# Two transformer layers with token merging, masked attention and routed experts

A Trainium2 kernel in raw Bass, and a series of changes to it. Each change is traced through the code, then its result is given.

The kernel gives each engine its own instruction queue inside one `nc.Block()`, and every ordering between queues is a semaphore increment matched by a `wait` or `wait_ge`. The batch is processed two items at a time, and `t` picks the item within a pair. In attention, `scores` on PE fills two alternating score banks with four heads each. `greatest` on DVE then writes masked, negated scores to `probs` and their minima to `neg_max`, and `exponentials` on ACT turns `probs` into exponentials in place. `attend` on PE transposes `probs` through `turn_bank`, multiplies by `v` into `mix_bank`, and `normalise` divides by `exp_sum`; routing and expert phases follow through DRAM buffers.

## The inputs

The reference program's inputs, by name, type and shape:

~~~text
x: float32 [16, 256, 256]
L0_tok_conv_w: float32 [256, 256, 2]
L0_tok_conv_b: float32 [256]
L0_tok_ln_gamma: float32 [256]
L0_tok_ln_beta: float32 [256]
L0_attn_Wq: float32 [256, 256]
L0_attn_Wk: float32 [256, 256]
L0_attn_Wv: float32 [256, 256]
L0_attn_Wo: float32 [256, 256]
L0_ffn_router_w: float32 [256, 16]
L0_ffn_router_b: float32 [16]
L0_ffn_w_gate: float32 [16, 256, 352]
L0_ffn_w_up: float32 [16, 256, 352]
L0_ffn_w_down: float32 [16, 352, 256]
L0_ffn_sw_gate: float32 [256, 352]
L0_ffn_sw_up: float32 [256, 352]
L0_ffn_sw_down: float32 [352, 256]
L1_attn_w_qkv: float32 [256, 768]
L1_attn_w_out: float32 [256, 256]
L1_ffn_gate_w: float32 [256, 64]
L1_ffn_gate_b: float32 [64]
L1_ffn_w1: float32 [64, 256, 1024]
L1_ffn_b1: float32 [64, 1024]
L1_ffn_w2: float32 [64, 1024, 256]
L1_ffn_b2: float32 [64, 256]
~~~

## The kernel

This version passes the check below. Parts that the changes do not touch are left out, as marked.

~~~python
from contextlib import ExitStack
import concourse.bass as bass
from concourse import mybir
F32 = mybir.dt.float32
BF16 = mybir.dt.bfloat16
I32 = mybir.dt.int32
U32 = mybir.dt.uint32
ALU = mybir.AluOpType
ACT = mybir.ActivationFunctionType
AX = mybir.AxisListType
P = 128
D = 256
DC = D // P
HEADS = 16
HD = D // HEADS
WINDOW = 64
EPS = 1e-5
BANK = 512
SCALE = HD ** -0.5
HEADS_PER_BANK = BANK // P
SBANKS = HEADS // HEADS_PER_BANK
MASKED = -1e30
SKIP = 1 << 20
GATHER_SUM_EPS = 1e-9
def wait(eng, sem, count):
    if not isinstance(count, int) or count > 0:
        eng.wait_ge(sem, count)
def settle(eng, i):
    if not isinstance(i, int):
        eng.nop(nofuse=True)
class Chain:
    def __init__(self, eng, sem, call, steps):
        self.eng, self.sem, self.base, self.steps, self.n = eng, sem, call * steps, steps, 0
    def link(self, instruction):
        instruction.then_inc(self.sem, 1)
        self.n += 1
        self.eng.wait_ge(self.sem, self.base + self.n)
    def end(self):
        assert self.n == self.steps, (self.n, self.steps)
def loop(eng, count, body):
    body(0, True, count == 1)
    if count > 2:
        with eng.Fori(1, count - 1) as i:
            body(i, False, False)
    if count > 1:
        body(count - 1, False, True)
def loop_from(eng, start, count, body):
    body(start, False, False)
    with eng.Fori(start + 1, count - 1) as i:
        body(i, False, False)
    body(count - 1, False, True)
def over(ap, axis, shape):
    return ap.unsqueeze(axis).to_broadcast(shape)
def build(nc, a, out):
    B, TOK, _ = a["x"].shape
    S = TOK // 2
    PAIRS = B // 2
    NE0, _, F0 = a["L0_ffn_w_gate"].shape
    NE1, _, F1 = a["L1_ffn_w1"].shape
    K0, K1 = 2, 3
    N = B * S
    C0 = -(-5 * N * K0 // (4 * NE0))
    C1 = 128
    FT = [(j * P, min(P, F0 - j * P)) for j in range(-(-F0 // P))]
    CT = [(j * P, min(P, C0 - j * P)) for j in range(-(-C0 // P))]
    NFT, NCT = len(FT), len(CT)
    J1 = F1 // P
    assert S == P and C1 == P and B % 2 == 0 and NFT == 3 and NCT == 3
    ctx = ExitStack()
    with ctx:
        def sb(name, shape, dt=F32):
            return ctx.enter_context(nc.sbuf_tensor(name, shape, dt))
        def sem(name):
            return ctx.enter_context(nc.semaphore(name))
        rows0 = nc.dram_tensor("rows0", [NE0 * C0, D], F32, kind="Internal").ap()
        y0 = nc.dram_tensor("y0", [NE0 * C0, D], F32, kind="Internal").ap()
        rows1 = nc.dram_tensor("rows1", [NE1 * C1, D], F32, kind="Internal").ap()
        y1 = nc.dram_tensor("y1", [NE1 * C1, D], F32, kind="Internal").ap()
        bank = [ctx.enter_context(nc.psum_tensor(f"bank{n}", [P, BANK], F32)) for n in range(8)]
# ... lines 80 to 163 left out
        def part(n):
            at[0] += n
            assert at[0] <= RING1 * SLOT1
            return arena[:, at[0] - n:at[0]]
# ... lines 168 to 174 left out
        hidT = [hidden[:, u * NFT * C0:(u + 1) * NFT * C0].rearrange("p (j n) -> p j n", j=NFT) for u in range(2)]
        silu = [part(BANK) for _ in range(3)]
        shT = hidden[:, 0:NFT * BANK].rearrange("p (j n) -> p j n", j=NFT)
        yrows = [part(NCT * D).rearrange("p (s d) -> p s d", s=NCT) for _ in range(2)]
        w1_sb = [arena[:, s * SLOT1:s * SLOT1 + DC * F1].rearrange("p (c f) -> p c f", c=DC) for s in range(RING1)]
        w2_sb = [arena[:, s * SLOT1 + DC * F1:(s + 1) * SLOT1].rearrange("p (j d) -> p j d", j=J1) for s in range(RING1)]
        dhidT = probs
        flat = probsT[:, :, :].rearrange("p b n -> p (b n)")
        drows = flat[:, 0:RING1 * D].rearrange("p (u d) -> p u d", u=RING1)
        drowsT = flat[:, RING1 * D:(RING1 + 2) * D].rearrange("p (u c n) -> p u c n", u=2, c=DC)
        dy = flat[:, (RING1 + 2) * D:(RING1 + 4) * D].rearrange("p (u d) -> p u d", u=2)
        stage = probs[:, :, :, :].rearrange("p a b c -> p (a b c)")
        conv_raw = stage[:, 0:2 * 2 * D].rearrange("p (m f) -> p m f", m=2)
        w_raw = stage[:, 4 * D:12 * D].rearrange("p (w m d) -> p w m d", w=4, m=2)
        b1_raw = stage[0:NE1, 12 * D:12 * D + F1]
        raw_in, dense_in, router_in, fill0, fill1 = (
            sem("raw_in"), sem("dense_in"), sem("router_in"), sem("fill0"), sem("fill1"))
        const_p, const_d, prep_full, prep_free = sem("const_p"), sem("const_d"), sem("prep_full"), sem("prep_free")
        class Layer:
            pass
        layers = []
        for n in range(2):
            L = Layer()
            L.n = n
            for name in ("x_loaded", "x_summed", "score_full", "max_done", "exp_done", "turn_full", "turned",
                         "pv_done", "inv_done", "mix_done", "back_full", "back_free", "scattered",
                         "tok_biased", "tok_steps", "tok_normed", "tok_scaled", "h_ready", "normed_ready",
                         "ffn_ready", "residual", "to_exp", "from_exp", "route_steps", "chosen_ready",
                         "slot_steps", "scatter_ready", "gates_ready", "index_ready", "gathered", "add_steps",
                         "running_zero", "input_added"):
                vars(L)[name] = sem(f"{name}_{n}")
            L.stat_steps = [sem(f"stat_steps_{n}{w}") for w in range(3)]
            L.moments_ready = [sem(f"moments_ready_{n}{w}") for w in range(3)]
            L.eps_added = [sem(f"eps_added_{n}{w}") for w in range(3)]
            L.rstd_ready = [sem(f"rstd_ready_{n}{w}") for w in range(3)]
            L.front_full = [sem(f"front_full_{n}{b}") for b in range(2)]
            L.front_free = [sem(f"front_free_{n}{b}") for b in range(2)]
            L.NF = 8 if n == 0 else 4
            L.KF = L.NF - 4
            L.NB = 5 if n == 0 else 7
            L.E, L.K, L.C = (NE0, K0, C0) if n == 0 else (NE1, K1, C1)
            L.mask = mask0 if n == 0 else mask1
            L.rows, L.y = (rows0, y0) if n == 0 else (rows1, y1)
            L.rw, L.rb = (router0, rb0) if n == 0 else (router1, rb1)
            if n == 0:
                L.w = [lambda c, o, w=w: wT0[:, w, c, o] for w in range(4)]
            else:
                L.w = [lambda c, o, w=w: w_qkv[:, c, w * D + o.start:w * D + o.stop] for w in range(3)]
                L.w.append(lambda c, o: w_out[:, c, o])
            layers.append(L)
        L0, L1 = layers
        sh_gu, sh_silu, sh_hid, sh_y, sh_add = (sem(s) for s in ("sh_gu", "sh_silu", "sh_hid", "sh_y", "sh_add"))
        ew_in = [sem(f"ew_in{s}") for s in range(2)]
        er_in = [sem(f"er_in{s}") for s in range(2)]
        ey_out = [sem(f"ey_out{s}") for s in range(2)]
# ... lines 230 to 239 left out
        FILLS = (NE0 * C0 * D // (P * 2048), NE1 * C1 * D // (P * 2048))
        def front(L, i, k):
            return k % 2, i * (L.NF // 2) + k // 2
        L0.fill, L1.fill = fill0, fill1
        GU = (2, 4, 0)
        ROUTER_LOADS = 9 + NFT
        ROUTE_STEPS, SLOT_STEPS = (14, 10), (5, 8)
        def head(b, j):
            return 8 * (j // 2) + 2 * b + j % 2
        def later(i, u):
            return (i + 1, u - RING1) if u >= RING1 else (i, u)
        block = ctx.enter_context(nc.Block())
        @block.sync
        def _(sp):
            x_rows = a["x"].rearrange("b (t k) d -> b t (k d)", k=2)
            def load_x(i, first):
                if not first:
                    for k in range(2):
                        b, n = front(L0, i - 1, k)
                        wait(sp, L0.front_full[b], n + 1)
                    wait(sp, L0.x_summed, i)
                sp.dma_start(x_in[:, :, :], x_rows[bass.ts(i, 2)].rearrange("b t f -> t b f")).then_inc(L0.x_loaded, 16)
            sp.dma_start(conv_raw, a["L0_tok_conv_w"].rearrange("(m o) i k -> o m (i k)", m=2)).then_inc(raw_in, 16)
            load_x(0, True)
# ... lines 264 to 266 left out
            def shared_row(dst, src):
                sp.dma_start(dst, src.rearrange("(a n) -> a n", a=1).to_broadcast([P, src.shape[0]])).then_inc(dense_in, 16)
# ... lines 269 to 271 left out
            def whole(dst, src):
                sp.dma_start(dst, src).then_inc(router_in, 16)
# ... lines 274 to 296 left out
            def load_rows(e, u, first):
                if not first:
                    wait(sp, ex_full, e - 1)
                s = er_in[u % 2]
                sp.dma_start(erows[u % 2][:, 0:full, :], rows0[bass.ds(e * C0, full * P)].rearrange("(s p) d -> p s d", p=P)).then_inc(s, 16)
                sp.dma_start(erows[u % 2][0:C0 - full * P, full, :], rows0[bass.ds(e * C0 + full * P, C0 - full * P)]).then_inc(s, 16)
            def store_y(e, u):
                wait(sp, e_yfree, (e + 1) * NCT)
                s = ey_out[u % 2]
                sp.dma_start(y0[bass.ds(e * C0, full * P)].rearrange("(s p) d -> p s d", p=P), yrows[u % 2][:, 0:full, :]).then_inc(s, 16)
                sp.dma_start(y0[bass.ds(e * C0 + full * P, C0 - full * P)], yrows[u % 2][0:C0 - full * P, full, :]).then_inc(s, 16)
            load_weights(0, 0, True)
            load_weights(1, 1, True)
            loop(sp, PAIRS, lambda i, first, last: None if first else load_x(i, False))
            sp.wait_ge(L0.scattered, 16 * 2 * K0 * PAIRS)
            load_rows(0, 0, True)
            load_rows(1, 1, True)
            def experts_b(i, first, last):
                for u in range(2):
                    e = 2 * i + u
                    if not last:
                        load_rows(e + 2, u, False)
                        load_weights(e + 2, u, False)
                    store_y(e, u)
# ... lines 321 to 323 left out
            def load_dw(e, u, first):
                if not first:
                    wait(sp, dy_full, e - RING1 + 1)
                sp.dma_start(w1_sb[u], a["L1_ffn_w1"][bass.ds(e, 1)].rearrange("a (p c) f -> p (a c) f", c=DC)).then_inc(dw_in[u], 16)
                sp.dma_start(w2_sb[u], a["L1_ffn_w2"][bass.ds(e, 1)].rearrange("a (p j) d -> p (a j) d", j=J1)).then_inc(dw_in[u], 16)
            def load_dr(e, u, first):
                if not first:
                    wait(sp, dx_full, e - RING1 + 1)
                sp.dma_start(drows[:, u, :], rows1[bass.ds(e * C1, C1)]).then_inc(dr_in[u], 16)
# ... lines 333 to 346 left out
            def result(i, first, last):
                for t in range(2):
                    wait(sp, out_ready, 2 * i + t + 1)
                    sp.dma_start(out[bass.ds(2 * i + t, 1)].rearrange("b p d -> p b d"), h[:, bass.ds(2 * i + t, 1), :]).then_inc(out_done[t], 16)
# ... lines 351 to 354 left out
        def _(pool):
# ... lines 356 to 377 left out
            def ln_scale(L, w, i):
                wait(pool, L.moments_ready[w], i + 1)
                settle(pool, i)
                g.tensor_scalar(var_eps[:, w, :], moments[:, w, :, 1], EPS, None, ALU.add).then_inc(L.eps_added[w], 1)
                pool.wait_ge(L.eps_added[w], i + 1)
                g.tensor_tensor(rstd[:, w, :], var_eps[:, w, :], half_neg[:, :], ALU.pow).then_inc(L.rstd_ready[w], 1)
            def sum_x(i):
                wait(pool, L0.x_loaded, 16 * (i + 1))
                wait(pool, L0.tok_biased, 2 * i)
                g.tensor_tensor(x_sum[:, :, :], x_in[:, :, 0:D], x_in[:, :, D:2 * D], ALU.add).then_inc(L0.x_summed, 1)
# ... lines 388 to 405 left out
            def gather(i):
                wait(pool, L1.index_ready, i + 1)
                settle(pool, i)
                for t in range(2):
                    for k in range(K0):
                        g.indirect_dma_start(gathered[:, t, k, :], None, y0,
                                             bass.IndirectOffsetOnAxis(ap=pair_i[:, k, t:t + 1], axis=0)).then_inc(L1.gathered, 16)
            def add_input(i):
                wait(pool, L0.ffn_ready, i + 1)
                hp = h[:, bass.ts(i, 2), :]
                g.tensor_tensor(hp, hp, ffn_in[:, :, :], ALU.add).then_inc(L0.input_added, 1)
            def front0(i, first):
                sum_x(i)
                ln_scale(L0, 2, i)
                affine(i, first)
                ln_scale(L0, 0, i)
# ... lines 422 to 457 left out
        def _(pe):
# ... lines 459 to 468 left out
            def prep_out(col, n=P):
                return front_bank[prep[0] % 2][:, col:col + n]
# ... lines 471 to 478 left out
            def front_job(L, i, k):
                b, n = front(L, i, k)
                wait(pe, L.front_free[b], n)
                return front_bank[b], L.front_full[b]
            def turn_x(i):
                wait(pe, L0.x_loaded, 16 * (i + 1))
                for t in range(2):
                    bk, full = front_job(L0, i, t)
# ... lines 487 to 489 left out
            def conv(i):
                for t in range(2):
                    wait(pe, L0.front_free[t], i * (L0.NF // 2) + 1)
                    bk, full = front_job(L0, i, 2 + t)
                    for c in range(2 * DC):
                        last = pe.matmul(bk[:, 0:D], xT[:, t, c, :], conv_wT[:, c, :], start=c == 0, stop=c == 2 * DC - 1)
                    last.then_inc(full, 1)
            def turn_normed(L, i):
                wait(pe, L.normed_ready, i + 1)
                bk, full = front_job(L, i, L.KF)
                for c in range(DC):
# ... lines 501 to 503 left out
            def project(L, i):
                b, n = front(L, i, L.KF)
                wait(pe, L.front_free[b], n + 1)
                for w in range(2):
                    bk, full = front_job(L, i, L.KF + 1 + w)
                    for m in range(DC):
                        for c in range(DC):
                            last = pe.matmul(bk[:, m * D:(m + 1) * D], L.w[w](c, slice(m * P, (m + 1) * P)),
                                             normedT[:, c, :], start=c == 0, stop=c == DC - 1)
                    last.then_inc(full, 1)
                bk, full = front_job(L, i, L.KF + 3)
                for t in range(2):
                    for c in range(DC):
                        last = pe.matmul(bk[:, t * D:(t + 1) * D], normedT[:, c, t * P:(t + 1) * P],
                                         L.w[2](c, slice(0, D)), start=c == 0, stop=c == DC - 1)
                last.then_inc(full, 1)
            def scores(L, i, t):
                if t == 0:
                    for k in (1, 2):
                        b, n = front(L, i, L.KF + k)
                        wait(pe, L.front_free[b], n + 1)
                for b in range(SBANKS):
                    wait(pe, L.max_done, 8 * i + 4 * t + b - 1)
                    row = 32 * b
                    for m in range(DC):
                        last = pe.matmul(score_bank[b % 2][:, 2 * m * P:2 * (m + 1) * P], qT[row:row + 32, m, t, :],
                                         kT[row:row + 32, m, t, :, :], start=True, stop=True)
                    last.then_inc(L.score_full, 1)
            def attend(L, i, t):
                def values(b):
                    n = 8 * i + 4 * t + b
                    wait(pe, L.turned, n + 1)
                    if b == 0:
                        fb, fn = front(L, i, L.KF + 3)
                        wait(pe, L.front_free[fb], fn + 1)
                        wait(pe, L.mix_done, 2 * i + t - 1)
                    for j in range(HEADS_PER_BANK):
                        hd = head(b, j)
                        last = pe.matmul(mix_bank[:, t * D + hd * HD:t * D + (hd + 1) * HD],
                                         probsT[:, b, j * P:(j + 1) * P], v[:, t, hd * HD:(hd + 1) * HD],
                                         start=True, stop=True)
                    last.then_inc(L.pv_done, 1)
                for b in range(SBANKS):
                    n = 8 * i + 4 * t + b
                    wait(pe, L.exp_done, n + 1)
                    wait(pe, L.turned, n - 1)
                    for j in range(HEADS_PER_BANK):
                        last = pe.transpose(turn_bank[b % 2][:, j * P:(j + 1) * P], probs[:, t, head(b, j), :], ident[:, :])
                    last.then_inc(L.turn_full, 1)
                    if b >= 1:
                        values(b - 1)
                values(SBANKS - 1)
            def back_job(L, i, k):
                wait(pe, L.back_free, i * L.NB + k)
            def turn_mixed(L, i):
                wait(pe, L.mix_done, 2 * i + 2)
                back_job(L, i, 0)
                for c in range(DC):
                    for t in range(2):
                        last = pe.transpose(back_bank[:, (2 * c + t) * P:(2 * c + t + 1) * P], mixed[:, t, c * P:(c + 1) * P], ident[:, :])
                last.then_inc(L.back_full, 1)
            def project_out(L, i):
                back_job(L, i, 1)
                for t in range(2):
                    for c in range(DC):
                        last = pe.matmul(back_bank[:, t * D:(t + 1) * D], mixedT[:, c, t * P:(t + 1) * P],
                                         L.w[3](c, slice(0, D)), start=c == 0, stop=c == DC - 1)
                last.then_inc(L.back_full, 1)
            def route(L, i, first):
                wait(pe, L.ffn_ready, i + 1)
                back_job(L, i, 2)
                for c in range(DC):
                    for t in range(2):
                        last = pe.transpose(back_bank[:, (2 * c + t) * P:(2 * c + t + 1) * P], ffn_in[:, t, c * P:(c + 1) * P], ident[:, :])
                last.then_inc(L.back_full, 1)
                back_job(L, i, 3)
                for t in range(2):
                    for c in range(DC):
                        last = pe.matmul(back_bank[:, t * L.E:(t + 1) * L.E], ffn_inT[:, c, t * P:(t + 1) * P],
                                         L.rw[:, c, :], start=c == 0, stop=c == DC - 1)
                last.then_inc(L.back_full, 1)
            def count(L, i):
                wait(pe, L.chosen_ready, i + 1)
                back_job(L, i, 4)
                for t in range(2):
                    col = back_bank[:, t * L.E:(t + 1) * L.E]
                    pe.matmul(col, before[:, :], chosen[:, t, 0:L.E], start=True, stop=False)
                    last = pe.matmul(col, ones_b[:, :], earlier[:, t, 0:L.E], start=False, stop=True)
                last.then_inc(L.back_full, 1)
            def turn_gates(i):
                wait(pe, L1.gates_ready, i + 1)
                back_job(L1, i, 5)
                settle(pe, i)
                for t in range(2):
                    last = pe.transpose(back_bank[0:NE1, t * P:(t + 1) * P], gates_e[:, t, :], ident[:, :])
                last.then_inc(L1.back_full, 1)
            def gated_b2(i):
                back_job(L1, i, 6)
                for t in range(2):
                    last = pe.matmul(back_bank[:, t * D:(t + 1) * D], gates_eT[:, t * P:(t + 1) * P], b2[:, :], start=True, stop=True)
                last.then_inc(L1.back_full, 1)
            def pairs(L):
                def body(i, first, last):
                    scores(L, i, 0)
                    if not first:
                        route(L, i - 1, False)
                    scores(L, i, 1)
                    if not first:
                        count(L, i - 1)
                    if not last and L is L0:
                        turn_x(i + 1)
                        conv(i + 1)
                    attend(L, i, 0)
                    if not first and L is L1:
                        turn_gates(i - 1)
                    attend(L, i, 1)
                    if not first and L is L1:
                        gated_b2(i - 1)
                    turn_mixed(L, i)
                    if not last:
                        turn_normed(L, i + 1)
                    project_out(L, i)
                    if not last:
                        project(L, i + 1)
# ... lines 628 to 638 left out
            def banks_empty(L):
                pe.wait_ge(L.max_done, SBANKS * B)
                pe.wait_ge(L.turned, SBANKS * B)
                pe.wait_ge(L.mix_done, B)
                for b in range(2):
                    pe.wait_ge(L.front_free[b], PAIRS * L.NF // 2)
# ... lines 645 to 755 left out
        def _(act):
# ... lines 757 to 761 left out
            def from_front(L, i, k):
                b, n = front(L, i, k)
                wait(act, L.front_full[b], n + 1)
                return front_bank[b], L.front_free[b]
            def keep_xT(i):
                for t in range(2):
                    wait(act, L0.front_full[t], (i - 1) * (L0.NF // 2) + 2)
                for t in range(2):
                    bk, free = from_front(L0, i, t)
                    act.activation(xT[:, t, :, :], bk[:, :].rearrange("p (c n) -> p c n", n=P), ACT.Copy).then_inc(free, 1)
            def keep_normedT(L, i):
                b, n = front(L, i - 1, L.KF + 3)
                wait(act, L.front_full[b], n + 1)
                bk, free = from_front(L, i, L.KF)
                act.activation(normedT[:, :, :], bk[:, :].rearrange("p (c n) -> p c n", c=DC), ACT.Copy).then_inc(free, 1)
            def keep_qkv(L, i):
                wait(act, L.score_full, 8 * i)
                bk, free = from_front(L, i, L.KF + 1)
                act.activation(qT[:, :, :, :], bk[:, :].rearrange("p (m t n) -> p m t n", m=DC, t=2), ACT.Copy).then_inc(free, 1)
                bk, free = from_front(L, i, L.KF + 2)
                for r in range(2):
                    last = act.activation(kT[:, :, :, r, :], bk[:, :].rearrange("p (m t n) -> p m t n", m=DC, t=2),
                                          ACT.Copy, scale=parity[:, r:r + 1])
                last.then_inc(free, 1)
                wait(act, L.pv_done, 8 * i)
                bk, free = from_front(L, i, L.KF + 3)
                act.activation(v[:, :, :], bk[:, :].rearrange("p (t n) -> p t n", t=2), ACT.Copy).then_inc(free, 1)
            def exponentials(L, i, t):
                wait(act, L.mix_done, 2 * i + t - 1)
                for b in range(SBANKS):
                    wait(act, L.max_done, 8 * i + 4 * t + b + 1)
                    for j in range(HEADS_PER_BANK):
                        hd = head(b, j)
                        last = act.activation(probs[:, t, hd, :], probs[:, t, hd, :], ACT.Exp, scale=-1.0,
                                              bias=neg_max[:, t, hd:hd + 1], accum_out=exp_sum[:, t, hd:hd + 1])
                    last.then_inc(L.exp_done, 1)
            def from_back(L, i, k):
                wait(act, L.back_full, i * L.NB + k + 1)
            def keep_mixedT(L, i):
                from_back(L, i, 0)
                act.activation(mixedT[:, :, :], back_bank[:, :].rearrange("p (c n) -> p c n", c=DC), ACT.Copy).then_inc(L.back_free, 1)
            def keep_ffn_inT(L, i):
                from_back(L, i, 2)
                src = back_bank[:, :].rearrange("p (c n) -> p c n", c=DC)
                if L is L0:
                    act.activation(all_inT[:, :, bass.ts(i, 2 * P)], src, ACT.Copy)
                act.activation(ffn_inT[:, :, :], src, ACT.Copy).then_inc(L.back_free, 1)
            def router_exp(L, i):
                wait(act, L.to_exp, i + 1)
                n = L.E if L is L0 else L.K
                act.activation(gate_p[:, :, 0:n], shifted[:, :, 0:n], ACT.Exp).then_inc(L.from_exp, 1)
            def keep_gatesT(i):
                from_back(L1, i, 5)
                act.activation(gates_eT[:, :], back_bank[0:NE1, 0:2 * P], ACT.Copy).then_inc(L1.back_free, 1)
            def pairs(L):
                def body(i, first, last):
                    exponentials(L, i, 0)
                    if not first:
                        keep_ffn_inT(L, i - 1)
                        router_exp(L, i - 1)
                    exponentials(L, i, 1)
                    if not last and L is L0:
                        keep_xT(i + 1)
                    if not first and L is L1:
                        keep_gatesT(i - 1)
                    keep_mixedT(L, i)
                    if not last:
                        keep_normedT(L, i + 1)
                        keep_qkv(L, i + 1)
# ... lines 831 to 841 left out
            def shared_silu(q, first, last):
                for j, (f, m) in enumerate(FT):
                    wait(act, sh_gu, 3 * q + j + 1)
                    wait(act, sh_hid, 3 * q + j - 2)
                    act.activation(silu[j][0:m, :], bank[GU[j]][0:m, :], ACT.Silu).then_inc(sh_silu, 1)
# ... lines 847 to 870 left out
        def _(dve):
# ... lines 872 to 884 left out
            def ln_stats(L, w, i, src):
                settle(dve, i)
                for t in range(2):
                    last = dve.bn_stats(stats[:, w, t, :], src(t))
                last.then_inc(L.stat_steps[w], 1)
                wait(dve, L.stat_steps[w], i + 1)
                settle(dve, i)
                for t in range(2):
                    last = dve.bn_aggr(moments[:, w, t, :], stats[:, w, t, :])
                last.then_inc(L.moments_ready[w], 1)
            def ln_apply(L, w, i, src, dst, done):
                wait(dve, L.rstd_ready[w], i + 1)
                wait(dve, L.moments_ready[w], i + 1)
                for t in range(2):
                    last = dve.tensor_scalar(dst(t), src(t), moments[:, w, t, 0:1], rstd[:, w, t:t + 1],
                                             ALU.subtract, ALU.mult)
                last.then_inc(done, 1)
            def h_tile(i):
                return lambda t: h[:, bass.ds(2 * i + t, 1), :].rearrange("p a d -> p (a d)")
            def mix_tokens(i, first):
                wait(dve, L0.x_summed, i + 1)
                if first:
                    dve.wait_ge(dense_in, 48)
                for t in range(2):
                    b, n = front(L0, i, 2 + t)
                    wait(dve, L0.front_full[b], n + 1)
                    dve.scalar_tensor_tensor(out=tok[:, t, :], in0=x_sum[:, t, :], scalar=0.5, in1=front_bank[b][:, 0:D],
                                             op0=ALU.mult, op1=ALU.add).then_inc(L0.front_free[b], 1)
                for t in range(2):
                    b, n = front(L0, i, 2 + t)
                    wait(dve, L0.front_free[b], n + 1)
                    dve.tensor_tensor(tok[:, t, :], tok[:, t, :], conv_b[:, :], ALU.add).then_inc(L0.tok_biased, 1)
                wait(dve, L0.tok_biased, 2 * i + 2)
                ln_stats(L0, 2, i, lambda t: tok[:, t, :])
            def add_gathered(i):
                wait(dve, L1.gathered, 16 * 2 * K0 * (i + 1))
                for k in range(K0):
                    for t in range(2):
                        ht = h_tile(i)(t)
                        last = dve.scalar_tensor_tensor(out=ht, in0=gathered[:, t, k, :], scalar=pair_w[:, k, t:t + 1],
                                                        in1=ht, op0=ALU.mult, op1=ALU.add)
                    last.then_inc(L1.add_steps, 1)
                    wait(dve, L1.add_steps, K0 * i + k + 1)
            def pair_indices(i):
                dve.tensor_copy(pair_w[:, 0:K0, :], all_w[0][:, 0:K0, bass.ts(i, 2)])
                dve.tensor_copy(pair_i[:, 0:K0, :], all_i[0][:, 0:K0, bass.ts(i, 2)]).then_inc(L1.index_ready, 1)
                wait(dve, L1.index_ready, i + 1)
            def front_a(L, i, first):
                if L is L0:
                    mix_tokens(i, first)
                else:
                    add_gathered(i)
                    ln_stats(L1, 0, i, h_tile(i))
            def front_b(L, i, last):
                if L is L0:
                    ln_apply(L0, 2, i, lambda t: tok[:, t, :], lambda t: tok[:, t, :], L0.tok_normed)
                elif not last:
                    pair_indices(i + 1)
            def front_c(L, i):
                if L is L0:
                    wait(dve, L0.h_ready, i + 1)
                    ln_stats(L0, 0, i, h_tile(i))
            def front_d(L, i):
                b, n = front(L, i - 1, L.KF)
                wait(dve, L.front_full[b], n + 1)
                ln_apply(L, 0, i, h_tile(i), lambda t: normed[:, t, :], L.normed_ready)
            def greatest(L, i, t):
                wait(dve, L.turn_full, 8 * i + 4 * t - 4)
                for b in range(SBANKS):
                    wait(dve, L.score_full, 8 * i + 4 * t + b + 1)
                    settle(dve, i)
                    for j in range(HEADS_PER_BANK):
                        hd = head(b, j)
                        last = dve.tensor_tensor_reduce(probs[:, t, hd, :], score_bank[b % 2][:, j * P:(j + 1) * P],
                                                        L.mask[:, :], -1.0, 3e38, ALU.add, ALU.min,
                                                        neg_max[:, t, hd:hd + 1])
                    last.then_inc(L.max_done, 1)
            def keep_turned(L, i, t):
                for b in range(SBANKS):
                    n = 8 * i + 4 * t + b
                    wait(dve, L.turn_full, n + 1)
                    wait(dve, L.pv_done, n - 3)
                    dve.tensor_copy(probsT[:, b, :], turn_bank[b % 2][:, :]).then_inc(L.turned, 1)
            def normalise(L, i, t):
                if t == 0:
                    wait(dve, L.back_full, (i - 1) * L.NB + 1)
                wait(dve, L.pv_done, 8 * i + 4 * t + 4)
                dve.reciprocal(exp_inv[:, t, :], exp_sum[:, t, :]).then_inc(L.inv_done, 1)
                wait(dve, L.inv_done, 2 * i + t + 1)
                dve.tensor_tensor(mixed[:, t, :].rearrange("p (h d) -> p h d", h=HEADS),
                                  mix_bank[:, t * D:(t + 1) * D].rearrange("p (h d) -> p h d", h=HEADS),
                                  over(exp_inv[:, t, :], 2, [P, HEADS, HD]), ALU.mult).then_inc(L.mix_done, 1)
            def residual(L, i):
                wait(dve, L.back_full, i * L.NB + 2)
                hp = h[:, bass.ts(i, 2), :]
                dve.tensor_tensor(hp, hp, back_bank[:, :].rearrange("p (t d) -> p t d", t=2), ALU.add).then_inc(L.back_free, 1)
                wait(dve, L.back_free, i * L.NB + 2)
                ln_stats(L, 1, i, h_tile(i))
            def expert_input(L, i):
                wait(dve, L.scattered, 16 * 2 * L.K * i)
                if L is L0:
                    wait(dve, L.input_added, i)
                ln_apply(L, 1, i, h_tile(i), lambda t: ffn_in[:, t, :], L.ffn_ready)
            def choose(L, i):
                E, K = L.E, L.K
                chain = Chain(dve, L.route_steps, i, ROUTE_STEPS[L.n])
                wait(dve, L.back_full, i * L.NB + 4)
                lg = logits[:, :, 0:E]
                dve.tensor_tensor(lg, back_bank[:, 0:2 * E].rearrange("p (t e) -> p t e", t=2),
                                  over(L.rb[:, 0:E], 1, [P, 2, E]), ALU.add).then_inc(L.back_free, 1)
                wait(dve, L.back_free, i * L.NB + 4)
                if L is L0:
                    chain.link(dve.tensor_reduce(rsmall[:, 0, :], lg, AX.X, ALU.max))
                    dve.tensor_tensor(shifted[:, :, 0:E], lg, over(rsmall[:, 0, :], 2, [P, 2, E]), ALU.subtract).then_inc(L.to_exp, 1)
                    wait(dve, L.from_exp, i + 1)
                    chain.link(dve.tensor_reduce(rsmall[:, 1, :], gate_p[:, :, 0:E], AX.X, ALU.add))
                    chain.link(dve.reciprocal(rsmall[:, 2, :], rsmall[:, 1, :]))
                    chain.link(dve.tensor_tensor(lg, gate_p[:, :, 0:E], over(rsmall[:, 2, :], 2, [P, 2, E]), ALU.mult))
                settle(dve, i)
                for t in range(2):
                    last = dve.max(top_v[:, t, :], logits[:, t, 0:E])
                chain.link(last)
                settle(dve, i)
                for t in range(2):
                    last = dve.max_index(top_i[:, t, :], top_v[:, t, :], logits[:, t, 0:E])
                chain.link(last)
                chain.link(dve.tensor_copy(top_f[:, :, :], top_i[:, :, :]))
                for k in range(K):
                    last = dve.tensor_tensor(onehot[:, k, :, 0:E], over(iota_e[:, 0:E], 1, [P, 2, E]),
                                             top_f[:, :, k:k + 1].to_broadcast([P, 2, E]), ALU.is_equal)
                chain.link(last)
                ch = chosen[:, :, 0:E]
                if K == 2:
                    chain.link(dve.tensor_tensor(ch, onehot[:, 0, :, 0:E], onehot[:, 1, :, 0:E], ALU.add))
                else:
                    chain.link(dve.tensor_tensor(product[:, 0, :, 0:E], onehot[:, 0, :, 0:E], onehot[:, 1, :, 0:E], ALU.add))
                    chain.link(dve.tensor_tensor(ch, product[:, 0, :, 0:E], onehot[:, 2, :, 0:E], ALU.add))
                dve.tensor_copy(earlier[:, 0, 0:E], running[:, 0:E])
                chain.link(dve.tensor_tensor(earlier[:, 1, 0:E], running[:, 0:E], chosen[:, 0, 0:E], ALU.add))
                dve.tensor_tensor(running[:, 0:E], earlier[:, 1, 0:E], chosen[:, 1, 0:E], ALU.add).then_inc(L.chosen_ready, 1)
                wait(dve, L.chosen_ready, i + 1)
                vals = top_v[:, :, 0:K]
                if L is L0:
                    chain.link(dve.tensor_tensor(rsmall[:, 3, :], top_v[:, :, 0], top_v[:, :, 1], ALU.add))
                    chain.link(dve.tensor_scalar(rsmall[:, 4, :], rsmall[:, 3, :], GATHER_SUM_EPS, None, ALU.add))
                else:
                    dve.tensor_tensor(shifted[:, :, 0:K], vals, top_v[:, :, 0:1].to_broadcast([P, 2, K]), ALU.subtract).then_inc(L.to_exp, 1)
                    wait(dve, L.from_exp, i + 1)
                    vals = gate_p[:, :, 0:K]
                    chain.link(dve.tensor_reduce(rsmall[:, 4, :], vals, AX.X, ALU.add))
                chain.link(dve.reciprocal(rsmall[:, 5, :], rsmall[:, 4, :]))
                chain.link(dve.tensor_tensor(weight[:, 0:K, :], vals.rearrange("p t k -> p k t"),
                                             over(rsmall[:, 5, :], 1, [P, K, 2]), ALU.mult))
                chain.end()
            def place(L, i):
                E, K, C = L.E, L.K, L.C
                chain = Chain(dve, L.slot_steps, i, SLOT_STEPS[L.n])
                wait(dve, L.back_full, i * L.NB + 5)
                dve.tensor_copy(count_sb[:, :, 0:E], back_bank[:, 0:2 * E].rearrange("p (t e) -> p t e", t=2)).then_inc(L.back_free, 1)
                wait(dve, L.back_free, i * L.NB + 5)
                for k in range(K):
                    last = dve.tensor_tensor(product[:, k, :, 0:E], onehot[:, k, :, 0:E], count_sb[:, :, 0:E], ALU.mult)
# ... lines 1047 to 1054 left out
                dve.tensor_tensor(all_w[L.n][:, 0:K, bass.ts(i, 2)], weight[:, 0:K, :], validf[:, 0:K, :], ALU.mult)
                dve.tensor_tensor(scatter_i[:, 0:K, :], slotf[:, 0:K, :], tmpf[:, 0:K, :], ALU.add).then_inc(L.scatter_ready, 1)
                if L is L1:
                    chain.link(dve.tensor_tensor(weight[:, 0:K, :], weight[:, 0:K, :], validf[:, 0:K, :], ALU.mult))
# ... lines 1059 to 1061 left out
                    chain.link(dve.tensor_tensor(product[:, 0, :, :], product[:, 0, :, :], product[:, 1, :, :], ALU.add))
                    dve.tensor_tensor(gates_e[:, :, :], product[:, 0, :, :], product[:, 2, :, :], ALU.add).then_inc(L.gates_ready, 1)
                chain.end()
            def add_b2(i):
                wait(dve, L1.back_full, i * L1.NB + 7)
                hp = h[:, bass.ts(i, 2), :]
                dve.tensor_tensor(hp, hp, back_bank[:, :].rearrange("p (t d) -> p t d", t=2), ALU.add).then_inc(L1.back_free, 1)
            def pairs(L):
                def body(i, first, last):
                    greatest(L, i, 0)
                    if not first:
                        choose(L, i - 1)
                    greatest(L, i, 1)
                    if not first:
                        place(L, i - 1)
                    if not last:
                        front_a(L, i + 1, False)
                    keep_turned(L, i, 0)
                    if not last:
                        front_b(L, i + 1, isinstance(i, int) and i + 2 == PAIRS)
                    normalise(L, i, 0)
                    keep_turned(L, i, 1)
                    if not last:
                        front_c(L, i + 1)
                    if not first and L is L1:
                        add_b2(i - 1)
                    normalise(L, i, 1)
                    if not last:
                        front_d(L, i + 1)
                    residual(L, i)
                    expert_input(L, i)
                dve.memset(running[:, :], 0.0).then_inc(L.running_zero, 1)
                dve.wait_ge(L.running_zero, 1)
                if L is L1:
                    pair_indices(0)
# ... lines 1097 to 1136 left out
            def result_b(i, u):
                e = 2 * i + u
                wait(dve, ey_out[u], 32 * i)
                for s, (r, m) in enumerate(CT):
                    wait(dve, e_y, NCT * e + s + 1)
                    dve.tensor_copy(yrows[u][0:m, s, :], bank[6 + (NCT * u + s) % 2][0:m, 0:D]).then_inc(e_yfree, 1)
# ... lines 1143 to 1173 left out
            def tile_indices(i, t):
                dve.tensor_copy(pair_w[:, :, t:t + 1], all_w[1][:, :, bass.ds(2 * i + t, 1)])
                dve.tensor_copy(pair_i[:, :, t:t + 1], all_i[1][:, :, bass.ds(2 * i + t, 1)]).then_inc(fin_index[t], 1)
                wait(dve, fin_index[t], i + 1)
# ... lines 1178 to 1194 left out
NAMES = ["x", "L0_tok_conv_w", "L0_tok_conv_b", "L0_tok_ln_gamma", "L0_tok_ln_beta", "L0_attn_Wq", "L0_attn_Wk",
# ... lines 1196 to 1198 left out
def kernel(**inputs):
# ... lines 1200 to 1204 left out
    a = {name: nc.dram_tensor(name, arrays[name].shape, F32, kind="ExternalInput").ap() for name in NAMES}
    b, tokens, d = arrays["x"].shape
    out = nc.dram_tensor("out", [b, tokens // 2, d], F32, kind="ExternalOutput").ap()
# ... lines 1208 to 1210 left out
~~~

## The check

Each version is built for the chip and then run in the instruction-level simulator with its race detector on. The run must end, and the outputs must be finite and agree with the reference within bounds. A version can fail by a data race (a PSUM bank conflict among them), a semaphore race, a deadlock, NaN or inf, wrong values, a read of memory that it has not written, or a refusal by the build. The simulator fills memory that was never written with NaN and refuses most reads of bytes that still belong to an earlier tile.

## Change 1, to the kernel above

This one passes the check and is taken as given; a later change starts from it.

~~~diff
--- before.py
+++ after.py
@@ -51,6 +51,48 @@
     body(count - 1, False, True)
 def over(ap, axis, shape):
     return ap.unsqueeze(axis).to_broadcast(shape)
+class Layer:
+    def __init__(self, sem, n):
+        self.n = n
+        self.x_loaded = sem(f"x_loaded_{n}")
+        self.x_summed = sem(f"x_summed_{n}")
+        self.score_full = sem(f"score_full_{n}")
+        self.max_done = sem(f"max_done_{n}")
+        self.exp_done = sem(f"exp_done_{n}")
+        self.turn_full = sem(f"turn_full_{n}")
+        self.turned = sem(f"turned_{n}")
+        self.pv_done = sem(f"pv_done_{n}")
+        self.inv_done = sem(f"inv_done_{n}")
+        self.mix_done = sem(f"mix_done_{n}")
+        self.back_full = sem(f"back_full_{n}")
+        self.back_free = sem(f"back_free_{n}")
+        self.scattered = sem(f"scattered_{n}")
+        self.tok_biased = sem(f"tok_biased_{n}")
+        self.tok_steps = sem(f"tok_steps_{n}")
+        self.tok_normed = sem(f"tok_normed_{n}")
+        self.tok_scaled = sem(f"tok_scaled_{n}")
+        self.h_ready = sem(f"h_ready_{n}")
+        self.normed_ready = sem(f"normed_ready_{n}")
+        self.ffn_ready = sem(f"ffn_ready_{n}")
+        self.residual = sem(f"residual_{n}")
+        self.to_exp = sem(f"to_exp_{n}")
+        self.from_exp = sem(f"from_exp_{n}")
+        self.route_steps = sem(f"route_steps_{n}")
+        self.chosen_ready = sem(f"chosen_ready_{n}")
+        self.slot_steps = sem(f"slot_steps_{n}")
+        self.scatter_ready = sem(f"scatter_ready_{n}")
+        self.gates_ready = sem(f"gates_ready_{n}")
+        self.index_ready = sem(f"index_ready_{n}")
+        self.gathered = sem(f"gathered_{n}")
+        self.add_steps = sem(f"add_steps_{n}")
+        self.running_zero = sem(f"running_zero_{n}")
+        self.input_added = sem(f"input_added_{n}")
+        self.stat_steps = [sem(f"stat_steps_{n}{w}") for w in range(3)]
+        self.moments_ready = [sem(f"moments_ready_{n}{w}") for w in range(3)]
+        self.eps_added = [sem(f"eps_added_{n}{w}") for w in range(3)]
+        self.rstd_ready = [sem(f"rstd_ready_{n}{w}") for w in range(3)]
+        self.front_full = [sem(f"front_full_{n}{b}") for b in range(2)]
+        self.front_free = [sem(f"front_free_{n}{b}") for b in range(2)]
 def build(nc, a, out):
     B, TOK, _ = a["x"].shape
     S = TOK // 2
~~~

## Change 2, on top of change 1

~~~diff
--- before.py
+++ after.py
@@ -232,25 +232,9 @@
         raw_in, dense_in, router_in, fill0, fill1 = (
             sem("raw_in"), sem("dense_in"), sem("router_in"), sem("fill0"), sem("fill1"))
         const_p, const_d, prep_full, prep_free = sem("const_p"), sem("const_d"), sem("prep_full"), sem("prep_free")
-        class Layer:
-            pass
         layers = []
         for n in range(2):
-            L = Layer()
-            L.n = n
-            for name in ("x_loaded", "x_summed", "score_full", "max_done", "exp_done", "turn_full", "turned",
-                         "pv_done", "inv_done", "mix_done", "back_full", "back_free", "scattered",
-                         "tok_biased", "tok_steps", "tok_normed", "tok_scaled", "h_ready", "normed_ready",
-                         "ffn_ready", "residual", "to_exp", "from_exp", "route_steps", "chosen_ready",
-                         "slot_steps", "scatter_ready", "gates_ready", "index_ready", "gathered", "add_steps",
-                         "running_zero", "input_added"):
-                vars(L)[name] = sem(f"{name}_{n}")
-            L.stat_steps = [sem(f"stat_steps_{n}{w}") for w in range(3)]
-            L.moments_ready = [sem(f"moments_ready_{n}{w}") for w in range(3)]
-            L.eps_added = [sem(f"eps_added_{n}{w}") for w in range(3)]
-            L.rstd_ready = [sem(f"rstd_ready_{n}{w}") for w in range(3)]
-            L.front_full = [sem(f"front_full_{n}{b}") for b in range(2)]
-            L.front_free = [sem(f"front_free_{n}{b}") for b in range(2)]
+            L = Layer(sem, n)
             L.NF = 8 if n == 0 else 4
             L.KF = L.NF - 4
             L.NB = 5 if n == 0 else 7
~~~

The change deletes the class `Layer` inside `build` and its semaphore assignments, and constructs each layer with `Layer(sem, n)` from the module-level class. Two things are to be checked: whether the constructor sets every attribute the deleted lines set, with the same list lengths and a distinct semaphore for each, and whether `Layer` and `sem` in `build` resolve to the module-level class and the helper that enters `ctx`.

The deleted tuple names 33 semaphores, from `"x_loaded"` to `"input_added"`, and stores each under its own name through `vars(L)[name]`. The constructor assigns the same 33 names in the same order, each with the string `name_n`. It then builds four lists of three (`stat_steps`, `moments_ready`, `eps_added`, `rstd_ready`) and two lists of two (`front_full`, `front_free`), with the deleted format strings. That is 49 semaphores per layer and 98 for both, every string different because the layer number and list index are part of it. `self.n = n` keeps `L.n`, which `ROUTE_STEPS[L.n]` and `all_w[L.n]` read. Every deleted attribute is present.

With `class Layer:` gone from `build`, the printed code of `build` no longer binds that name, so `Layer(sem, n)` finds the module-level class, defined above `build`. The argument `sem` is the inner function that returns `ctx.enter_context(nc.semaphore(name))`, and the comprehensions in `__init__` close over that parameter. Each semaphore is therefore entered once in `ctx`, and the lines from `L.NF` onward set the remaining fields.

Verdict: it passes the check.

Result: the version passed the check.

## Change 3, to the kernel above

~~~diff
--- before.py
+++ after.py
@@ -791,7 +791,7 @@
                 for b in range(SBANKS):
                     wait(act, L.max_done, 8 * i + 4 * t + b + 1)
                     for j in range(HEADS_PER_BANK):
-                        hd = head(b, j)
+                        hd = HEADS_PER_BANK * b + j
                         last = act.activation(probs[:, t, hd, :], probs[:, t, hd, :], ACT.Exp, scale=-1.0,
                                               bias=neg_max[:, t, hd:hd + 1], accum_out=exp_sum[:, t, hd:hd + 1])
                     last.then_inc(L.exp_done, 1)
~~~

The change makes `exponentials` index `probs`, `neg_max` and `exp_sum` with `HEADS_PER_BANK * b + j`, while `greatest` and `attend` keep `head(b, j)`. Two things are to be checked: whether `max_done` at `8 * i + 4 * t + b + 1` covers every `probs` and `neg_max` slot that `exponentials` reads for `b`, and whether `exp_done` at `n + 1` covers every `probs` slot that `attend` transposes for `b`.

`greatest` at `b` = 0 writes `head(0, j)`, which is slots 0, 1, 8, 9 of `probs` and `neg_max`, and then raises `max_done` to 1. In the first pair `exponentials` at `t` = 0, `b` = 0 waits for `max_done` at 1, its only wait there, and now processes slots 0, 1, 2, 3. Slot 2 is `head(1, 0)`: DVE writes it as the first reduction of `b` = 1, whose increment takes `max_done` to 2. ACT reaches slot 2 with its third activation, having waited for one `max_done` increment only. Its read and in-place write of `probs` slot 2 and its read of `neg_max` slot 2 are unordered against that DVE write, so ACT may take scores that are not there yet.

At the second place `exp_done` at `n + 1` covers slots 0 to 3 for `b` = 0, while `attend` transposes 0, 1, 8, 9; ACT reaches 8 and 9 only at `b` = 2. That count is short as well, but `attend` comes later, and the first bank of the first pair has already raced.

Verdict: it fails with a data race.

Result: the version failed with a data race.

~~~text
RaceCondition: Single-core race (core 0)
READ(probs) without proper synchronization with prior op WRITE(probs) which is DVE instruction #38, but this READ is only synchronized with DVE instructions through #37.
Prior Instruction I-4091 : DVE TENSOR_TENSOR_REDUCE_ADD_MIN wait:S[score_full_0]>=2 out=[dt.float32@probs_set+256:[[4096, 128], [1, 128]], dt.float32@neg_max_set+2:[[32, 128], [1, 1]]] in=[dt.float32@bank1_set:[[512, 128], [1, 128]], dt.float32@mask0_set:[[128, 128], [1, 128]], 300000000000000000000000000000000000000, -1] isa_opcode=174 verify=True op_name=TENSOR_TENSOR_REDUCE_ADD_MIN rd1_en=True subdim=0 shape=CustomDveShape.TTSS imm2=0.0 row=1 perf_max=0 stateful=False 
[cut]
~~~

## Change 4, to the kernel above

~~~diff
--- before.py
+++ after.py
@@ -524,9 +524,9 @@
                         wait(pe, L.front_free[b], n + 1)
                 for b in range(SBANKS):
                     wait(pe, L.max_done, 8 * i + 4 * t + b - 1)
-                    row = 32 * b
-                    for m in range(DC):
-                        last = pe.matmul(score_bank[b % 2][:, 2 * m * P:2 * (m + 1) * P], qT[row:row + 32, m, t, :],
+                    for r in range(2):
+                        m, row = b // 2, 32 * (2 * (b % 2) + r)
+                        last = pe.matmul(score_bank[b % 2][:, 2 * r * P:2 * (r + 1) * P], qT[row:row + 32, m, t, :],
                                          kT[row:row + 32, m, t, :, :], start=True, stop=True)
                     last.then_inc(L.score_full, 1)
             def attend(L, i, t):
~~~

The change makes `scores` fill each score bank from two 32-row groups of one chunk `m` instead of one row group of both chunks. Two things are to be checked: whether block `j` of `score_bank[b % 2]` holds head `head(b, j)`, as `greatest` and `attend` index it, and whether the two matmuls of one `b`, reading different row groups, can both safely write that bank.

Rows 32g of chunk `m` hold heads 8m + 2g and 8m + 2g + 1. With `m` = `b // 2` and g = 2 * (b % 2) + r, block `j` of the bank now holds head 4b + j. `greatest` still stores it in slot `head(b, j)`, and `attend` pairs that slot with the `v` columns of `head(b, j)`. At `b` = 0, block 2 is head 2 filed as head 8. This gives wrong values, but they show only in a comparison after the run.

For the first bank of the first pair, `r` = 0 uses stationary rows 0:32 and `r` = 1 rows 32:64, two row tiles of the array. Each matmul writes 256 fp32 columns of `score_bank[0]` on all 128 partitions. The Trainium skill (PSUM — Partial Sum Buffer) says different row tiles may not access one bank at the same time, that software must order them, and that four or more columns raise a collision error. Between the two matmuls stands no wait; `max_done` is awaited once per `b`. The second can therefore run concurrently with the first into the same bank and quadrants.

Verdict: it fails with a data race.

Result: the version failed with a data race.

~~~text
PsumBankConflict: PSUM bank conflict (core 0): PE WRITE(bank0) and the earlier PE WRITE(bank0) both use PSUM bank 0, partitions 0-31, and nothing orders them: the earlier instruction is PE instruction #65 and engine PE is only synchronized with PE instructions through #60. PSUM collision: two Tensor Engine matmuls from different row tiles (stationary operands at SBUF partitions 0 and 32, tiling mode 32x128) write the same PSUM bank quadrant (partitions 0-127 and 0-127) without ordering. The PE array runs different row tiles of one tiling mode concurrently; on trn2 this is NRT error 1004 (PSUM_COLLISION) at 4 or more fp32 columns per matmul and silently wrong sums at 1-2 columns. Order the two with a semaphore wait, or put them on different banks. (neuron-cc's scheduler fences such pairs, in a pass concourse does not run; Tile serializes the accesses to each PSUM bank.)
[cut]
~~~
